# A change to a kernel

A Trainium2 kernel in raw Bass. Each change is traced through the code before it is run; then its result is given, and at the end why.

## The inputs

From the reference program:

~~~python
kernel_name = 'mk_hybrid_d1_jaxref_r8_6f90a3'
~~~

The reference program's inputs, by name, type and shape:

~~~text
L0_attn_a_x: float32 [4, 1024, 128]
L0_attn_a_w_attn: float32 [256, 128]
L0_attn_a_b_attn: float32 [256]
L0_attn_a_w_k2: float32 [128, 128]
L0_attn_a_b_k2: float32 [128]
L0_attn_a_w_proj: float32 [128, 128]
L0_attn_a_b_proj: float32 [128]
L0_attn_b_W_in: float32 [128, 512]
L0_attn_b_conv_w: float32 [256, 1, 4]
L0_attn_b_conv_b: float32 [256]
L0_attn_b_W_x: float32 [256, 96]
L0_attn_b_W_dt: float32 [64, 256]
L0_attn_b_b_dt: float32 [256]
L0_attn_b_A_log: float32 [256, 16]
L0_attn_b_D: float32 [256]
L0_attn_b_W_out: float32 [256, 128]
L0_ffn_sw1: float32 [128, 256]
L0_ffn_sw2: float32 [128, 256]
L0_ffn_sw3: float32 [256, 128]
L0_ffn_ew1: float32 [8, 128, 256]
L0_ffn_ew2: float32 [8, 128, 256]
L0_ffn_ew3: float32 [8, 256, 128]
L0_ffn_rw: float32 [128, 8]
L0_ffn_rb: float32 [8]
~~~

## The kernel

This version passes the check below. Parts that the changes do not touch are left out, as marked.

~~~python
from contextlib import ExitStack
import concourse.bass as bass
from concourse import mybir
ALU = mybir.AluOpType
ACT = mybir.ActivationFunctionType
AX = mybir.AxisListType
F32 = mybir.dt.float32
BF16 = mybir.dt.bfloat16
I32 = mybir.dt.int32
P = 128
B, T, D = 4, 1024, 128
N = B * T
HEADS, HD = 16, 8
GH = 4
GPB = HEADS // GH
# ... lines 16 to 22 left out
EPS = 1e-5
MINUS = -1e30
UNIT = 512
UPT = UNIT // P
ds = bass.ds
class Mem:
    def __init__(self, nc, ctx, stage):
        self.nc, self.ctx, self.stage, self.sems = nc, ctx, stage, []
    def sb(self, name, shape, dt=F32):
        return self.ctx.enter_context(self.nc.sbuf_tensor(f"{self.stage}_{name}", shape, dt))
    def ps(self, name, shape, dt=F32):
        return self.ctx.enter_context(self.nc.psum_tensor(f"{self.stage}_{name}", shape, dt))
    def sem(self, name):
        self.sems.append(self.ctx.enter_context(self.nc.semaphore(f"{self.stage}_{name}")))
        return self.sems[-1]
# ... lines 38 to 43 left out
    def pair(self, name):
        return [self.sem(f"{name}{k}") for k in range(2)]
class Turns:
    def __init__(self, eng, name, strides, room=4, first=0):
        self.eng = eng
        self.kept = {s: eng.alloc_register(f"{name}_turn_x{s}") for s in strides}
        self.scratch = [eng.alloc_register(f"{name}_value{n}") for n in range(room)]
        self.held = {}
        for s, r in self.kept.items():
            eng.reg_mov(r, s * first)
    def step(self):
        self.held = {}
        for s, r in self.kept.items():
            self.eng.reg_add(r, r, s)
    def at(self, stride, c):
        if c == 0:
            return self.kept[stride]
        if (stride, c) in self.held:
            return self.held[stride, c]
        if len(self.held) == len(self.scratch):
            r = self.held.pop(next(iter(self.held)))
        else:
            r = self.scratch[len(self.held)]
        self.held[stride, c] = r
        self.eng.reg_add(r, self.kept[stride], c)
        return r
class Linear:
    def __init__(self, turns, i, a=1, b=0):
        self.turns, self.i, self.a, self.b = turns, i, a, b
    def __mul__(self, n):
        return Linear(self.turns, self.i, self.a * n, self.b * n)
    def __add__(self, n):
        return Linear(self.turns, self.i, self.a, self.b + n)
    def __sub__(self, n):
        return self + -n
def now(v):
    return v.turns.at(v.a, v.b) if isinstance(v, Linear) else v
def constants(nc, m, dram):
    c = {}
    c["ident"] = m.sb("ident", [P, P])
# ... lines 84 to 89 left out
    filled, made, zero_stored = m.sem("filled"), m.sem("made"), m.sem("zero_stored")
# ... lines 91 to 128 left out
        stats = m.sb("stats", [P, UPT, 6])
        mv = [m.sb(f"mv{k}", [P, UPT, 2]) for k in range(2)]
        veps = m.sb("veps", [P, UPT])
        power = m.sb("power", [P, UPT])
        rstd = [m.sb(f"rstd{k}", [P, UPT]) for k in range(2)]
        xn = [m.sb(f"xn{k}", [P, UPT, D]) for k in range(2)]
        vp = [m.sb(f"vp{k}", [P, UPT, HEADS, HD + 1]) for k in range(2)]
        xnT = [m.sb(f"xnT{k}", [P, UNIT]) for k in range(2)]
# ... lines 137 to 144 left out
        veps_ready, passed = m.pair("veps"), m.sem("passed")
        x_loaded, stat, mean, rstd_ready, xn_ready = (m.pair(n) for n in ("x_loaded", "stat", "mean", "rstd", "xn_ready"))
        vp_ready, xT_made, xT_ready, mm_done = (m.pair(n) for n in ("vp_ready", "xT_made", "xT_ready", "mm_done"))
# ... lines 148 to 150 left out
        def unit_of(t, i, k):
            at = ds(i * T + k * UNIT, UNIT) if not isinstance(i, int) else slice(i * T + k * UNIT, i * T + (k + 1) * UNIT)
            return t[at, :].rearrange("(j p) d -> p j d", p=P)
        def ahead(i, k):
            return (i, 1) if k == 0 else (i + 1, 0)
# ... lines 156 to 164 left out
                def stores(i, k, more):
                    sp.wait_ge(xn_ready[k], i * UPT + UPT)
                    sp.dma_start(unit_of(dram["xn"], i, k), xn[k][:]).then_inc(xn_stored[k], 16)
                    if more:
                        sp.dma_start(x[k][:], unit_of(a["x"], i + 1, k)).then_inc(x_loaded[k], 16)
                    sp.wait_ge(vp_ready[k], i + 1)
                    sp.dma_start(unit_of(dram["vp"], i, k), vp[k][:].rearrange("p j h d -> p j (h d)")).then_inc(vp_stored[k], 16)
# ... lines 172 to 251 left out
                    turned = nc.tensor.transpose(psw[:, j * P:(j + 1) * P], wrow[:, j, :], c["ident"][:])
# ... lines 253 to 264 left out
                            turned = nc.tensor.transpose(psx[k][:, j * P:(j + 1) * P], xn[k][:, j, :], c["ident"][:])
# ... lines 266 to 318 left out
                def rstd_of(i, k):
                    pool.wait_ge(mean[k], i * UPT + UPT)
                    if not isinstance(i, int) or i + k:
                        pool.wait_ge(rstd_ready[1 - k], i + k)
                    pool.wait_ge(xn_ready[k], i * UPT)
                    pool.sem_inc(passed, 1)
                    nc.gpsimd.tensor_scalar(veps[:], mv[k][:, :, 1], EPS, 1.0, ALU.add, ALU.mult).then_inc(veps_ready[k], 1)
                    pool.wait_ge(veps_ready[k], i + 1)
                    nc.gpsimd.tensor_tensor(rstd[k][:], veps[:], power[:], ALU.pow).then_inc(rstd_ready[k], 1)
# ... lines 328 to 339 left out
QW = 512
# ... lines 341 to 347 left out
    at = max(j * P, ch * QW)
# ... lines 349 to 386 left out
def attention(nc, dram, c):
    with ExitStack() as ctx:
# ... lines 389 to 405 left out
        ps_o = [m.ps(f"ps_o{ch}", [P, QW]) for ch in range(2)]
        filled, passed, ones_ready, ones_stored = (m.sem(n) for n in ("filled", "passed", "ones_ready", "ones_st"))
# ... lines 408 to 486 left out
                done = nc.tensor.transpose(ps_o[ch][:, b * P:(b + 1) * P], o[ch][:, b * P:(b + 1) * P], c["ident"][:])
# ... lines 488 to 586 left out
        def pool_group(pool, g, k, nxt, loads):
            for d, u in enumerate(DIAGONALS):
                pool.wait_ge(prob_done, now(g * SPG + (ENDS[u] + 1)))
                pool.sem_inc(passed, 1)
                nc.gpsimd.affine_select(out=prob[u % RING][:, :, 0:P], in_=prob[u % RING][:, :, 0:P], compare_op=ALU.is_ge, fill=0.0,
                                        base=0, pattern=[[0, GH], [1, P]], channel_multiplier=-1).then_inc(masked, 1)
# ... lines 593 to 705 left out
def memory(nc, dram, c, a):
    with ExitStack() as ctx:
# ... lines 708 to 724 left out
        y_loaded, v_loaded, ka_loaded, qa_loaded, x_loaded = (m.sem(n) for n in ("y_ld", "v_ld", "ka_ld", "qa_ld", "x_ld"))
# ... lines 726 to 729 left out
        p_done, xb_ready, x1_ready, x1_stored, passed = (m.sem(n) for n in ("p_done", "xb_ready", "x1_ready", "x1_st", "passed"))
# ... lines 731 to 774 left out
        with nc.Block() as block:
# ... lines 776 to 800 left out
                nc.tensor.transpose(ps_t[:, 0:P], wrow[:], c["ident"][:]).then_inc(w_turned, 1)
# ... lines 802 to 809 left out
                        done = nc.tensor.transpose(ps_t[:, b * P:(b + 1) * P], kaT[:, b * P:(b + 1) * P], c["ident"][:])
# ... lines 811 to 819 left out
                                done = nc.tensor.transpose(ps_t[:, b * P:(b + 1) * P], yt[:, b, :], c["ident"][:])
# ... lines 821 to 837 left out
            def _(dve):
# ... lines 839 to 846 left out
                with dve.Fori(0, B) as turn:
# ... lines 848 to 861 left out
                    for half in range(2):
# ... lines 863 to 865 left out
                        nc.vector.tensor_tensor(x1[:, half * HALF:(half + 1) * HALF, :], ps_p[:], xb[:, half * HALF:(half + 1) * HALF, :],
                                                ALU.add).then_inc(x1_ready, 1)
                    turns.step()
            @block.scalar
            def _(act):
                def batch(i, turn):
                    act.wait_ge(ka_turned, now(i * 1 + 1))
                    act.wait_ge(state_done, now(i * 7))
                    nc.scalar.activation(ka[:].rearrange("p j n -> p (j n)"), ps_t[:], ACT.Copy).then_inc(ka_ready, 1)
                    act.wait_ge(y_turned, now(i * 1 + 1))
                    act.wait_ge(p_done, now(i * 2))
                    nc.scalar.activation(yT[:], ps_t[:], ACT.Copy).then_inc(yT_ready, 1)
# ... lines 878 to 883 left out
                    for hg in range(GPB):
                        for half in range(2):
                            act.wait_ge(y_done, now(i * 32 + (hg * BLK + (half + 1) * HALF)))
                            nc.scalar.activation(ymT[:, hg, half * HALF * P:(half + 1) * HALF * P],
                                                 ps_y[half][:].rearrange("p j n -> p (j n)"), ACT.Copy).then_inc(ym_ready, 1)
# ... lines 889 to 894 left out
                turns = Turns(act, "mem_act", MEM_STRIDES, first=1)
                with act.Fori(1, B) as turn:
                    batch(Linear(turns, turn), turn)
                    turns.step()
                act.wait_ge(x1_stored, B * 32)
            @block.gpsimd
            def _(pool):
                pool.wait_ge(bias_ready, 1)
                with pool.Fori(0, B) as i:
                    pool.wait_ge(x_loaded, i * 16 + 16)
                    pool.wait_ge(x1_ready, i * 2)
                    nc.gpsimd.tensor_tensor(xb[:], x[:], bias2[:].unsqueeze(1).broadcast_to([P, BLK, P]), ALU.add).then_inc(xb_ready, 1)
        m.clear()
EXPERTS, HIDDEN, TOP = 8, 256, 2
HC = HIDDEN // P
TILES_IN = N // P
SUB = 2
ROWS = SUB * P
TILES_EX = TOP * N // ROWS + EXPERTS
REGION = N + ROWS
EW = 2 * HIDDEN + HC * D
IDLE = EXPERTS * REGION
FULL = TOP * N // ROWS
ROWS_EX = IDLE + (TILES_EX - FULL) * ROWS
PADS = EXPERTS + TILES_EX - FULL
XROW = D + 2
# ... lines 921 to 931 stand in the diff
    with ExitStack() as ctx:
        m = Mem(nc, ctx, stage)
        w = m.sb("w", [P, EXPERTS, EW])
        count = m.sb("count", [P, EXPERTS])
        base = m.sb("base", [P, N // P, D]) if dst is not None else None
        base_loaded = m.sem("base_ld")
        t = table_memory(m)
        w_loaded = m.sem("w_ld")
        route(nc, dram, c, a, stage + "r", src, w, w_loaded, count, t)
        run_experts(nc, dram, c, stage + "e", w, w_loaded, t, base, base_loaded)
        if dst is not None:
            join(nc, dram, stage + "j", dst, base, base_loaded)
        m.clear()
def route(nc, dram, c, a, stage, src, w, w_loaded, count, t):
    with ExitStack() as ctx:
        m = Mem(nc, ctx, stage)
# ... lines 948 to 959 stand in the diff
        number = m.sb("number", [P, UPT, EXPERTS])
        region = m.sb("region", [P, EXPERTS])
        gap = m.sb("gap", [P, TOP, UPT])
        tanh = m.sb("tanh", [P, TOP, UPT])
# ... lines 964 to 970 stand in the diff
        zeros = m.sb("zeros", [P, PADS * SUB, XROW])
        counti = m.sb("counti", [1, EXPERTS], I32)
        ps_x, ps_r = m.ps("ps_x", [P, UNIT]), m.ps("ps_r", [P, UPT, EXPERTS])
# ... lines 974 to 1257 stand in the diff
                               allow_small_or_imprecise_dtypes=True).then_inc(made, 1)
# ... lines 1259 to 1275 stand in the diff
    one = [1, TILES_EX]
    t = {n: m.sb(n, [P, EXPERTS]) for n in ("tiles", "ends", "starts", "onesv")}
    t["tilesi"] = m.sb("tilesi", [P, EXPERTS], I32)
    t.update({n: m.sb(n, tab) for n in ("tile", "enum", "begun", "over", "mine", "rows")})
    t.update({n: m.sb(n, one) for n in ("eid", "first", "idle")})
    t.update({n: m.sb(n, one, I32) for n in ("at_expert", "firsti")})
    return t
def make_table(nc, dve, t, count, step_dve, tabled):
    tiles, tilesi, ends, starts, onesv = t["tiles"], t["tilesi"], t["ends"], t["starts"], t["onesv"]
    tile, enum, begun, over, mine, rows, idle = (t[n] for n in ("tile", "enum", "begun", "over", "mine", "rows", "idle"))
    eid, first, at_expert, firsti = t["eid"], t["first"], t["at_expert"], t["firsti"]
    steps = 0
    def did(done):
        nonlocal steps
        steps += 1
        done.then_inc(step_dve, 1)
        dve.wait_ge(step_dve, steps)
    did(nc.vector.tensor_scalar(tiles[:], count[:], float(ROWS - 1), None, ALU.add))
    did(nc.vector.tensor_copy(tilesi[:], tiles[:]))
    did(nc.vector.tensor_scalar(tilesi[:], tilesi[:], ROWS.bit_length() - 1, None, ALU.arith_shift_right))
    did(nc.vector.tensor_copy(tiles[:], tilesi[:]))
    did(nc.vector.tensor_tensor_scan(ends[:], onesv[:], tiles[:], 0.0, ALU.mult, ALU.add))
    did(nc.vector.tensor_tensor(starts[:], ends[:], tiles[:], ALU.subtract))
    wide = [1, TILES_EX, EXPERTS]
# ... lines 1300 to 1305 left out
    nc.vector.tensor_copy(at_expert[:], eid[:]).then_inc(tabled, 1)
# ... lines 1307 to 1311 left out
    nc.vector.tensor_copy(firsti[:], first[:]).then_inc(tabled, 1)
def run_experts(nc, dram, c, stage, w, w_loaded, t, base, base_loaded):
    with ExitStack() as ctx:
# ... lines 1315 to 1319 left out
        act1 = [m.sb(f"act{q}", [P, HC, ROWS]) for q in range(2)]
        hid = [m.sb(f"hid{q}", [P, HC, ROWS]) for q in range(2)]
        out = [m.sb(f"out{q}", [P, SUB, D]) for q in range(OUTS)]
        ps_x = [m.ps(f"ps_x{q}", [P, UNIT]) for q in range(2)]
        ps_h = [[m.ps(f"ps_h{n}{q}", [P, HC, ROWS]) for q in range(2)] for n in range(2)]
        ps_o = [m.ps(f"ps_o{q}", [P, UPT, D]) for q in range(2)]
        step, passed = m.sem("step"), m.sem("passed")
        loaded = [m.sem(f"loaded{q}") for q in range(AHEAD)]
        sent = dram[stage + "_sent"]
        x_made, xT_ready, h1_done, h2_done, act_ready, hid_ready = (m.sem(n) for n in ("x_made", "xT", "h1_done", "h2_done", "act", "hid"))
        o_done, out_ready, w12_ready = m.sem("o_done"), m.sem("out"), m.sem("w12")
# ... lines 1331 to 1346 left out
        with nc.Block() as block:
# ... lines 1348 to 1410 left out
                            done = nc.tensor.transpose(ps_x[q % 2][:, j * P:(j + 1) * P], x[q][:, j, 0:D], c["ident"][:])
# ... lines 1412 to 1414 left out
            def _(act):
                turns = Turns(act, stage + "_act", EXPERT_STRIDES, first=1)
                def body(i, at, q, on):
                    s = i * AHEAD + q
                    if on[2]:
# ... lines 1420 to 1424 left out
                        for j in range(SUB):
                            nc.scalar.activation(out[tq % OUTS][:, j, :], ps_o[z][:, j, :], ACT.Copy,
                                                 scale=x[tq][:, j, GATE:GATE + 1]).then_inc(out_ready, 1)
# ... lines 1428 to 1433 left out
                    if on[0]:
# ... lines 1435 to 1437 left out
                        nc.scalar.activation(xT[q % 2][:], ps_x[q % 2][:, 0:ROWS], ACT.Copy).then_inc(xT_ready, 1)
                pipeline(body, turns, act, [0, 1, 3])
            @block.gpsimd
            def _(pool):
                turns = Turns(pool, stage + "_pool", sorted(set(EXPERT_STRIDES + [SUB * AHEAD])), first=1)
                def body(i, at, q, on):
                    s = i * AHEAD + q
                    for j in range(SUB):
                        pool.wait_ge(out_ready, now(s * SUB + (j + 1)))
                        pool.sem_inc(passed, 1)
                        nc.gpsimd.indirect_dma_start(dram["ey"], bass.IndirectOffsetOnAxis(ap=x[q][:, j, TOKEN:TOKEN + 1].bitcast(I32), axis=0),
                                                     out[q % OUTS][:, j, :], None).then_inc(sent[q], 16)
                pipeline(body, turns, pool, [0])
                for q in range(AHEAD):
                    pool.wait_ge(sent[q], TILES_EX // AHEAD * SUB * 16)
        m.clear()
def join(nc, dram, stage, dst, base, base_loaded):
    with ExitStack() as ctx:
# ... lines 1456 to 1461 left out
        both_ready, out_ready, stored = m.sem("both"), m.sem("out"), m.sem("stored")
        def unit_of(t, u):
            return t[u * UNIT:(u + 1) * UNIT, :].rearrange("(j p) d -> p j d", p=P)
        def wide(t):
            return t.rearrange("p (j d) -> p j d", d=D)
        with nc.Block() as block:
            @block.sync
            def _(sp):
                for u in range(units):
                    sp.dma_start(wide(y[0][:, u, :]), unit_of(dram["ey"], u)).then_inc(y_loaded[u], 16)
                for u in range(units):
                    sp.wait_ge(out_ready, u + 1)
                    sp.dma_start(unit_of(dst, u), wide(out[u][:])).then_inc(stored, 16)
                sp.wait_ge(stored, units * 16)
            @block.scalar
            def _(act):
                for u in range(units):
                    act.dma_start(wide(y[1][:, u, :]), unit_of(dram["ey"][N:, :], u)).then_inc(y_loaded[u], 16)
            @block.vector
            def _(dve):
                dve.wait_ge(base_loaded, 16)
                for u in range(units):
                    dve.wait_ge(y_loaded[u], 32)
                    nc.vector.tensor_tensor(both[u % 2][:], y[0][:, u, :], y[1][:, u, :], ALU.add).then_inc(both_ready, 1)
                    dve.wait_ge(both_ready, u + 1)
                    nc.vector.tensor_tensor(out[u][:], both[u % 2][:], base[:, u * UPT:(u + 1) * UPT, :].rearrange("p j d -> p (j d)"),
                                            ALU.add).then_inc(out_ready, 1)
        m.clear()
def routing_scratch(nc, m, dram, stages):
# ... lines 1491 to 1497 stand in the diff
BC = 2 * STATES
NS = STATES * CH
ITEMS = 9
AT = {2: [0], 3: [1], 4: [2], 5: [3], 6: [4], 7: [5, 6], 8: [7], 9: [8, 9], 10: [10, 11], 11: [12], 12: [13], 13: [14], 14: [15]}
FINISH_AT, OUT_AT = 2, 3
LAG = 2
SCAN_STRIDES = sorted({1, 2, 4, 16, 48, STATES, NS, ITEMS, UPT})
def scan(nc, dram, c, a, kept, dst):
    with ExitStack() as ctx:
        m = Mem(nc, ctx, "ssm")
        win, wconv = m.sb("win", [P, 2 * INNER]), m.sb("wconv", [P, TAPS, INNER])
        half = [m.sb(f"half{n}", [P, UPT, D]) for n in range(TOP)]
        src = [dram["base"], dram["ey"][0:N, :], dram["ey"][N:TOP * N, :]]
# ... lines 1511 to 1513 left out
        wdt, wout = m.sb("wdt", [DT_RANK, INNER]), m.sb("wout", [P, CH, D])
        pick = m.sb("pick", [P, BC, P], BF16)
        x = [m.sb(f"x{k}", [P, UPT, D]) for k in range(2)]
        stats, mv = m.sb("stats", [P, UPT, 6]), m.sb("mv", [P, UPT, 2])
        veps, power, rstd = m.sb("veps", [P, UPT]), m.sb("power", [P, UPT]), m.sb("rstd", [P, UPT])
        xn, xr = m.sb("xn", [P, UPT, D]), m.sb("xr", [P, UPT, D])
        xnT = [m.sb(f"xnT{k}", [P, TAPS - 1 + UNIT]) for k in range(2)]
# ... lines 1521 to 1539 left out
        w_loaded, w_ready, filled, passed, passed_sp, a_ready = (m.sem(n) for n in ("w_ld", "w_ready", "filled", "passed", "passed_sp", "a_ready"))
        x_loaded, stat, mean, veps_ready, rstd_ready, xn_ready = (m.pair(n) for n in ("x_ld", "stat", "mean", "veps", "rstd", "xn"))
        item_done, item_free, gated_ready = (m.pair(n) for n in ("item_done", "item_free", "gated"))
        halo, xr_loaded = m.sem("halo"), m.pair("xr_ld")
# ... lines 1544 to 1548 left out
        yd_ready, yg_ready, o_done, out_ready, out_stored = (m.pair(n) for n in ("yd", "yg", "o_done", "out", "out_st"))
# ... lines 1550 to 1560 left out
                done = nc.tensor.transpose(ps_m[:, j * P:(j + 1) * P], xn[:, j, :], c["ident"][:])
# ... lines 1562 to 1707 left out
                nc.tensor.matmul(ps_y[ch][:], c["ident"][:], hc[ch][r % 2][:], start=r == 0, stop=r == STATES - 1).then_inc(y_done[k], 1)
# ... lines 1709 to 1782 left out
        def unit_of(t, i, k):
            at = i * T + k * UNIT
            return t[slice(at, at + UNIT) if isinstance(at, int) else ds(at, UNIT), :].rearrange("(j p) d -> p j d", p=P)
# ... lines 1786 to 1948 left out
    dram = {"xn": scratch("xn_dram", (N + 1, D)), "vp": scratch("vp_dram", (N, HEADS * (HD + 1))),
            "fT": scratch("fT_dram", (2, P, N)), "parts": scratch("parts_dram", (4 * PARTS, B, P, T), BF16),
            "yar": scratch("yar_dram", (16, T, 32)), "x1": scratch("x1_dram", (N, D))}
    x2, x3 = scratch("x2_dram", (N, D)), scratch("x3_dram", (N, D))
    experts = {"sw1": sw1, "sw2": sw2, "sw3": sw3, "ew1": ew1, "ew2": ew2, "ew3": ew3, "rw": rw, "rb": rb}
# ... lines 1954 to 1986 left out
~~~

## The check

Each version is built for the chip and then run in the instruction-level simulator with its race detector on. The run must end, and the outputs must be finite and agree with the reference within bounds. A version can fail by a data race, a semaphore race, a deadlock, NaN or inf, wrong values, a read of memory that it has not written, or a refusal by the build. The simulator fills memory that was never written with NaN and refuses most reads of bytes that still belong to an earlier tile.

## Change 1, to the kernel above

~~~diff
--- before.py
+++ after.py
@@ -921,11 +921,10 @@
 TOKEN, GATE = D, D + 1
 PADROW = TOP * N
 AHEAD = 8
-OUTS = 4
-ROUTE_STRIDES = [2, 4, 8, 16, 32, 128]
+OUTS = 8
+UNITS_IN = N // UNIT
+DEEP = 4
 EXPERT_STRIDES = [AHEAD, 16, SUB * 16]
-def unit_no(i, k):
-    return slice(i * 2 + k, i * 2 + k + 1) if isinstance(i, int) else ds(i * 2 + k, 1)
 def past(s, n):
     return not isinstance(s, int) or s >= n
 def ffn(nc, dram, c, a, stage, src, dst):
@@ -948,12 +947,12 @@
         sw1, sw3 = m.sb("sw1", [P, 2, HIDDEN]), m.sb("sw3", [P, HC, D])
         rw, rb = m.sb("rw", [P, EXPERTS]), m.sb("rb", [P, EXPERTS])
         ones, before = m.sb("ones", [P, P], BF16), m.sb("before", [P, P], BF16)
-        x = [m.sb(f"x{k}", [P, UPT, D]) for k in range(2)]
-        xr = [m.sb(f"xr{k}", [P, UPT, D]) for k in range(2)]
+        x = [m.sb(f"x{k}", [P, UPT, D]) for k in range(DEEP)]
         stats, mv = m.sb("stats", [P, UPT, 6]), [m.sb(f"mv{k}", [P, UPT, 2]) for k in range(2)]
-        veps, power, rstd = m.sb("veps", [P, UPT]), m.sb("power", [P, UPT]), [m.sb(f"rstd{k}", [P, UPT]) for k in range(2)]
-        xn = [m.sb(f"xn{k}", [P, TOP, UPT, XROW]) for k in range(2)]
-        ids = m.sb("ids", [P, TOP, 2 * B * UPT], I32)
+        rstd = [m.sb(f"rstd{k}", [P, UPT]) for k in range(2)]
+        veps, power = [m.sb(f"veps{k}", [P, UPT]) for k in range(2)], m.sb("power", [P, UPT])
+        xn = [m.sb(f"xn{k}", [P, TOP, UPT, XROW]) for k in range(DEEP)]
+        ids = m.sb("ids", [P, TOP, UNITS_IN * UPT], I32)
         xnT = [m.sb(f"xnT{k}", [P, UNIT]) for k in range(2)]
         logits, top = m.sb("logits", [P, UPT, EXPERTS]), m.sb("top", [P, UPT, EXPERTS])
         index, order = m.sb("index", [P, UPT, EXPERTS], mybir.dt.uint32), m.sb("order", [P, UPT, EXPERTS])
@@ -964,7 +963,7 @@
         pick = m.sb("pick", [P, TOP, UPT, EXPERTS])
         chosen = m.sb("chosen", [P, UPT + 1, EXPERTS], BF16)
         row, rows = m.sb("row", [P, UPT, EXPERTS]), m.sb("rows", [P, TOP, UPT, EXPERTS])
-        rowf, pos = m.sb("rowf", [P, TOP, UPT]), [m.sb(f"pos{k}", [P, TOP, UPT], I32) for k in range(2)]
+        rowf, pos = m.sb("rowf", [P, TOP, UPT]), [m.sb(f"pos{k}", [P, TOP, UPT], I32) for k in range(DEEP)]
         act1 = [m.sb(f"act{h}", [P, UNIT]) for h in range(HC)]
         hid = [m.sb(f"hid{h}", [P, UNIT]) for h in range(HC)]
         base = [m.sb(f"base{k}", [P, UPT, D]) for k in range(2)]
@@ -974,284 +973,266 @@
         ps_k = m.ps("ps_k", [P, UPT + 1, EXPERTS])
         ps_h = [[m.ps(f"ps_h{w}{h}", [P, UNIT]) for h in range(HC)] for w in range(2)]
         ps_o = m.ps("ps_o", [P, UPT, D])
-        s_loaded, ready, passed, counted = m.sem("s_ld"), m.sem("ready"), m.sem("passed"), m.sem("counted")
-        x_loaded, xr_loaded, xT_made, stored = m.pair("x_ld"), m.pair("xr_ld"), m.sem("xT_made"), m.pair("stored")
-        stat, mean, veps_ready, rstd_ready, xn_ready = (m.sem(n) for n in ("stat", "mean", "veps", "rstd", "xn"))
+        s_loaded, ready, counted = m.sem("s_ld"), m.sem("ready"), m.sem("counted")
+        x_loaded, stored = [m.sem(f"x_ld{k}") for k in range(DEEP)], m.pair("stored")
+        stat, mean, veps_ready, rstd_ready, xn_ready, xT_made = (m.sem(n) for n in ("stat", "mean", "veps", "rstd", "xn", "xT_made"))
         xT_ready, r_done, logits_ready, top_ready, index_ready, order_ready = (m.sem(n) for n in ("xT", "r_done", "logits", "top", "index", "order"))
         gap_ready, tanh_ready, gate_ready, pick_ready, chosen_ready = (m.sem(n) for n in ("gap", "tanh", "gate", "pick", "chosen"))
         ranked, row_ready, rows_ready, rowf_ready, pos_ready, count_ready = (m.sem(n) for n in ("ranked", "row", "rows", "rowf", "pos", "count"))
         h_done, act_ready, hid_ready, o_done, base_ready = (m.sem(n) for n in ("h_done", "act", "hid", "o_done", "base"))
-        pads_stored, twin_ready, id_ready = m.sem("pads"), m.sem("twin"), m.sem("id")
-        made, step_dve, tabled = m.sem("made"), m.sem("step_dve"), m.sem("tabled")
-        scattered = dram[stage + "_sent"]
-        def unit_of(t, i, k):
-            at = ds(i * T + k * UNIT, UNIT) if not isinstance(i, int) else slice(i * T + k * UNIT, i * T + (k + 1) * UNIT)
-            return t[at, :].rearrange("(j p) d -> p j d", p=P)
-        def ahead(i, k):
-            return (i, 1) if k == 0 else (i + 1, 0)
-        def mean_dve(dve, i, k):
-            u = i * 2 + k
-            dve.wait_ge(x_loaded[k], now(i * 16 + 16))
-            dve.wait_ge(mean, now(u * UPT))
+        pads_stored, twin_ready, id_ready = m.pair("pads"), m.sem("twin"), m.sem("id")
+        made, step_dve, tabled, passed = m.sem("made"), m.sem("step_dve"), m.sem("tabled"), m.sem("passed")
+        sent = dram[stage + "_sent"]
+        def unit_of(t, u):
+            return t[u * UNIT:(u + 1) * UNIT, :].rearrange("(j p) d -> p j d", p=P)
+        def turns_of(u):
+            return u // DEEP
+        def mean_dve(dve, u):
+            k = u % DEEP
+            dve.wait_ge(x_loaded[k], turns_of(u) * 16 + 16)
+            dve.wait_ge(mean, u * UPT)
+            if u >= 2:
+                dve.wait_ge(xn_ready, (u - 1) * UPT)
             for j in range(UPT):
                 nc.vector.bn_stats(stats[:, j, :], x[k][:, j, :]).then_inc(stat, 1)
-            dve.wait_ge(stat, now(u * UPT + UPT))
-            dve.sem_inc(passed, 1)
+            dve.wait_ge(stat, u * UPT + UPT)
             for j in range(UPT):
-                nc.vector.bn_aggr(mv[k][:, j, :], stats[:, j, :]).then_inc(mean, 1)
-        def norm_dve(dve, i, k):
-            u = i * 2 + k
-            dve.wait_ge(rstd_ready, now(u + 1))
-            dve.wait_ge(scattered[k], now(i * 128))
-            dve.wait_ge(xT_made, now(u * 1))
+                nc.vector.bn_aggr(mv[u % 2][:, j, :], stats[:, j, :]).then_inc(mean, 1)
+            dve.wait_ge(mean, u * UPT + UPT)
+            if u >= 2:
+                dve.wait_ge(rstd_ready, u - 1)
+            nc.vector.tensor_scalar(veps[u % 2][:], mv[u % 2][:, :, 1], EPS, None, ALU.add).then_inc(veps_ready, 1)
+        def norm_dve(dve, u):
+            k = u % DEEP
+            dve.wait_ge(rstd_ready, u + 1)
+            if u >= DEEP:
+                dve.wait_ge(sent[k], turns_of(u) * (TOP * UPT * 16))
+                dve.wait_ge(xT_made, u - DEEP + 1)
             for j in range(UPT):
-                nc.vector.tensor_scalar(xn[k][:, 0, j, 0:D], x[k][:, j, :], mv[k][:, j, 0:1], rstd[k][:, j:j + 1],
+                nc.vector.tensor_scalar(xn[k][:, 0, j, 0:D], x[k][:, j, :], mv[u % 2][:, j, 0:1], rstd[u % 2][:, j:j + 1],
                                         ALU.subtract, ALU.mult).then_inc(xn_ready, 1)
-        def choose_dve(dve, i, k):
-            u = i * 2 + k
-            dve.wait_ge(r_done, now(u + 1))
+        def choose_dve(dve, u):
+            dve.wait_ge(r_done, u + 1)
             nc.vector.tensor_tensor(logits[:], ps_r[:], rb[:].unsqueeze(1).broadcast_to([P, UPT, EXPERTS]), ALU.add).then_inc(logits_ready, 1)
-            dve.wait_ge(logits_ready, now(u + 1))
-            dve.sem_inc(passed, 1)
+            dve.wait_ge(logits_ready, u + 1)
             for j in range(UPT):
                 nc.vector.max(top[:, j, :], logits[:, j, :]).then_inc(top_ready, 1)
-            dve.wait_ge(top_ready, now(u * UPT + UPT))
-            dve.sem_inc(passed, 1)
+            dve.wait_ge(top_ready, u * UPT + UPT)
             for j in range(UPT):
                 nc.vector.max_index(index[:, j, :], top[:, j, :], logits[:, j, :]).then_inc(index_ready, 1)
-            dve.wait_ge(tanh_ready, now(u * 1))
+            dve.wait_ge(tanh_ready, u)
             for n in range(TOP):
                 nc.vector.tensor_tensor(gap[:, n, :], top[:, :, n], top[:, :, 1 - n], ALU.subtract).then_inc(gap_ready, 1)
-            dve.wait_ge(index_ready, now(u * UPT + UPT))
+            dve.wait_ge(index_ready, u * UPT + UPT)
             nc.vector.tensor_copy(order[:], index[:]).then_inc(order_ready, 1)
-            dve.wait_ge(order_ready, now(u + 1))
-            dve.wait_ge(chosen_ready, now(u * 1))
+            dve.wait_ge(order_ready, u + 1)
+            dve.wait_ge(chosen_ready, u)
             for n in range(TOP):
                 nc.vector.tensor_tensor(pick[:, n], number[:], order[:, :, n:n + 1].broadcast_to([P, UPT, EXPERTS]), ALU.is_equal).then_inc(pick_ready, 1)
-            dve.wait_ge(pick_ready, now(u * 2 + 2))
-            dve.wait_ge(ranked, now(u * 1))
+            dve.wait_ge(pick_ready, u * 2 + 2)
+            dve.wait_ge(ranked, u)
             nc.vector.tensor_tensor(chosen[:, 0:UPT, :], pick[:, 0], pick[:, 1], ALU.add).then_inc(chosen_ready, 1)
-        def place_dve(dve, i, k, turn):
-            u = i * 2 + k
-            at = (turn * 2 + k) * UPT
-            nc.vector.tensor_copy(xn[k][:, :, :, TOKEN].bitcast(I32),
-                                  ids[:, :, slice(at, at + UPT) if isinstance(at, int) else ds(at, UPT)]).then_inc(id_ready, 1)
-            dve.wait_ge(tanh_ready, now(u + 1))
-            nc.vector.tensor_scalar(xn[k][:, :, :, GATE], tanh[:], 0.5, 0.5, ALU.mult, ALU.add).then_inc(gate_ready, 1)
-            dve.wait_ge(ranked, now(u + 1))
-            dve.wait_ge(count_ready, now(u * 1))
+        def place_dve(dve, u):
+            k = u % DEEP
+            dve.wait_ge(ranked, u + 1)
+            dve.wait_ge(count_ready, u)
             nc.vector.tensor_tensor(row[:], ps_k[:, 0:UPT, :], count[:].unsqueeze(1).broadcast_to([P, UPT, EXPERTS]), ALU.add).then_inc(row_ready, 1)
-            dve.wait_ge(row_ready, now(u + 1))
+            dve.wait_ge(row_ready, u + 1)
             nc.vector.tensor_tensor(count[:], count[:], ps_k[:, UPT, :], ALU.add).then_inc(count_ready, 1)
             for n in range(TOP):
                 nc.vector.tensor_tensor(rows[:, n], pick[:, n], row[:], ALU.mult).then_inc(rows_ready, 1)
-            dve.wait_ge(rows_ready, now(u * 2 + 2))
+            dve.wait_ge(rows_ready, u * 2 + 2)
             nc.vector.tensor_reduce(rowf[:], rows[:], AX.X, ALU.add).then_inc(rowf_ready, 1)
-            dve.wait_ge(rowf_ready, now(u + 1))
-            dve.wait_ge(scattered[k], now(i * 128))
+            dve.wait_ge(rowf_ready, u + 1)
             nc.vector.tensor_copy(pos[k][:], rowf[:]).then_inc(pos_ready, 1)
-        def share_dve(dve, i, k):
-            u = i * 2 + k
-            for h in range(HC):
-                dve.wait_ge(act_ready, now(u * 2 + h + 1))
-                dve.wait_ge(o_done, now(u * 1))
-                nc.vector.tensor_tensor(hid[h][:], act1[h][:], ps_h[1][h][:], ALU.mult).then_inc(hid_ready, 1)
-        def base_dve(dve, i, k):
-            u = i * 2 + k
-            dve.wait_ge(o_done, now(u + 1))
-            dve.wait_ge(stored[k], now(i * 16))
-            dve.wait_ge(xr_loaded[k], now(i * 16 + 16))
-            nc.vector.tensor_tensor(base[k][:], ps_o[:], xr[k][:], ALU.add).then_inc(base_ready, 1)
-        def turn_pe(i, k):
-            u = i * 2 + k
-            nc.tensor.wait_ge(xn_ready, now(u * UPT + UPT))
-            nc.tensor.wait_ge(xT_ready, now(u * 1))
+        def label_dve(dve, u):
+            k = u % DEEP
+            nc.vector.tensor_copy(xn[k][:, :, :, TOKEN].bitcast(I32), ids[:, :, u * UPT:(u + 1) * UPT]).then_inc(id_ready, 1)
+            dve.wait_ge(tanh_ready, u + 1)
+            nc.vector.tensor_scalar(xn[k][:, :, :, GATE], tanh[:], 0.5, 0.5, ALU.mult, ALU.add).then_inc(gate_ready, 1)
+        def share_dve(dve, u, h):
+            dve.wait_ge(act_ready, u * HC + h + 1)
+            dve.wait_ge(h_done, u * 2 * HC + 2 * h + 2)
+            dve.wait_ge(o_done, u)
+            nc.vector.tensor_tensor(hid[h][:], act1[h][:], ps_h[1][h][:], ALU.mult).then_inc(hid_ready, 1)
+        def base_dve(dve, u):
+            dve.wait_ge(o_done, u + 1)
+            if u >= 2:
+                dve.wait_ge(stored[u % 2], u // 2 * 16)
+            nc.vector.tensor_tensor(base[u % 2][:], ps_o[:], x[u % DEEP][:], ALU.add).then_inc(base_ready, 1)
+        def turn_pe(u):
+            nc.tensor.wait_ge(xn_ready, u * UPT + UPT)
+            nc.tensor.wait_ge(xT_ready, u)
             for j in range(UPT):
-                done = nc.tensor.transpose(ps_x[:, j * P:(j + 1) * P], xn[k][:, 0, j, 0:D], c["ident"][:])
+                done = nc.tensor.transpose(ps_x[:, j * P:(j + 1) * P], xn[u % DEEP][:, 0, j, 0:D], c["ident"][:])
             done.then_inc(xT_made, 1)
-            nc.tensor.wait_ge(xT_ready, now(u + 1))
-            nc.tensor.wait_ge(logits_ready, now(u * 1))
+        def logits_pe(u):
+            nc.tensor.wait_ge(xT_ready, u + 1)
+            nc.tensor.wait_ge(logits_ready, u)
             for j in range(UPT):
-                done = nc.tensor.matmul(ps_r[:, j, :], xnT[k][:, j * P:(j + 1) * P], rw[:], start=True, stop=True)
+                done = nc.tensor.matmul(ps_r[:, j, :], xnT[u % 2][:, j * P:(j + 1) * P], rw[:], start=True, stop=True)
             done.then_inc(r_done, 1)
-        def share_pe(i, k):
-            u = i * 2 + k
-            nc.tensor.wait_ge(hid_ready, now(u * 2))
-            for h in range(HC):
-                for w in range(2):
-                    nc.tensor.matmul(ps_h[w][h][:], sw1[:, w, h * P:(h + 1) * P], xnT[k][:], start=True, stop=True).then_inc(h_done, 1)
-        def rank_pe(i, k):
-            u = i * 2 + k
-            nc.tensor.wait_ge(chosen_ready, now(u + 1))
-            nc.tensor.wait_ge(count_ready, now(u * 1))
+        def share_pe(u, h):
+            nc.tensor.wait_ge(xT_ready, u + 1)
+            nc.tensor.wait_ge(hid_ready, max((u - 1) * HC + h + 1, 0))
+            for w in range(2):
+                nc.tensor.matmul(ps_h[w][h][:], sw1[:, w, h * P:(h + 1) * P], xnT[u % 2][:], start=True, stop=True).then_inc(h_done, 1)
+        def rank_pe(u):
+            nc.tensor.wait_ge(chosen_ready, u + 1)
+            nc.tensor.wait_ge(count_ready, u)
             nc.tensor.matmul(ps_k[:], before[:], chosen[:], start=True, stop=True)
             for j in range(UPT):
                 done = nc.tensor.matmul(ps_k[:, j + 1:, :], ones[:], chosen[:, j:j + 1, :].broadcast_to([P, UPT - j, EXPERTS]),
                                         start=False, stop=True, skip_group_check=True)
             done.then_inc(ranked, 1)
-        def back_pe(i, k):
-            u = i * 2 + k
-            nc.tensor.wait_ge(hid_ready, now(u * 2 + 2))
-            nc.tensor.wait_ge(base_ready, now(u * 1))
+        def back_pe(u):
+            nc.tensor.wait_ge(hid_ready, u * HC + HC)
+            nc.tensor.wait_ge(base_ready, u)
             for j in range(UPT):
                 for h in range(HC):
                     done = nc.tensor.matmul(ps_o[:, j, :], hid[h][:, j * P:(j + 1) * P], sw3[:, h, :], start=h == 0, stop=h == HC - 1)
             done.then_inc(o_done, 1)
+        def turned_act(act, u):
+            act.wait_ge(xT_made, u + 1)
+            if u >= 2:
+                act.wait_ge(h_done, (u - 1) * 2 * HC)
+                act.wait_ge(r_done, u - 1)
+            nc.scalar.activation(xnT[u % 2][:], ps_x[:], ACT.Copy).then_inc(xT_ready, 1)
+        def twin_act(act, u):
+            k = u % DEEP
+            act.wait_ge(xn_ready, u * UPT + UPT)
+            nc.scalar.activation(xn[k][:, 1, :, 0:D], xn[k][:, 0, :, 0:D], ACT.Copy).then_inc(twin_ready, 1)
+        def silu_act(act, u, h):
+            act.wait_ge(h_done, u * 2 * HC + 2 * h + 1)
+            act.wait_ge(hid_ready, max((u - 1) * HC + h + 1, 0))
+            nc.scalar.activation(act1[h][:], ps_h[0][h][:], ACT.Silu).then_inc(act_ready, 1)
+        def tanh_act(act, u):
+            act.wait_ge(gap_ready, u * 2 + 2)
+            act.wait_ge(gate_ready, u)
+            nc.scalar.activation(tanh[:], gap[:], ACT.Tanh, scale=0.5).then_inc(tanh_ready, 1)
+        def pads(eng, sem, experts):
+            for e in experts:
+                n = eng.value_load(counti[0:1, e:e + 1], min_val=0, max_val=N)
+                eng.dma_start(dram["ex"][ds(n + e * REGION, ROWS), :].rearrange("(j p) d -> p j d", p=P),
+                              zeros[:, e * SUB:(e + 1) * SUB, :]).then_inc(sem, 16)
         with nc.Block() as block:
             @block.sync
             def _(sp):
-                for k in range(2):
-                    sp.dma_start(x[k][:], unit_of(src, 0, k)).then_inc(x_loaded[k], 16)
+                sp.dma_start(x[0][:], unit_of(src, 0)).then_inc(x_loaded[0], 16)
                 sp.dma_start(rw[:], a["rw"]).then_inc(s_loaded, 16)
                 sp.dma_start(rb[:], a["rb"].rearrange("(o n) -> o n", o=1).broadcast_to([P, EXPERTS])).then_inc(s_loaded, 16)
+                sp.dma_start(x[1][:], unit_of(src, 1)).then_inc(x_loaded[1], 16)
                 for h, n in enumerate(("sw1", "sw2")):
                     sp.dma_start(sw1[:, h, :], a[n]).then_inc(s_loaded, 16)
                 sp.dma_start(sw3[:], a["sw3"].rearrange("(h p) n -> p h n", p=P)).then_inc(s_loaded, 16)
+                for u in range(2, DEEP):
+                    sp.dma_start(x[u][:], unit_of(src, u)).then_inc(x_loaded[u], 16)
                 for h, n in enumerate(("ew1", "ew2")):
                     sp.dma_start(w[:, :, h * HIDDEN:(h + 1) * HIDDEN], a[n].rearrange("e p n -> p e n")).then_inc(w_loaded, 16)
                 for h in range(HC):
                     sp.dma_start(w[:, :, 2 * HIDDEN + h * D:2 * HIDDEN + (h + 1) * D],
                                  a["ew3"][:, h * P:(h + 1) * P, :].rearrange("e p n -> p e n")).then_inc(w_loaded, 16)
-                def stores(i, k, more):
-                    if more:
-                        sp.wait_ge(xn_ready, i * 8 + (k + 1) * UPT)
-                        sp.dma_start(x[k][:], unit_of(src, i + 1, k)).then_inc(x_loaded[k], 16)
-                    sp.wait_ge(base_ready, i * 2 + k + 1)
-                    sp.dma_start(unit_of(dram["base"], i, k), base[k][:]).then_inc(stored[k], 16)
-                    if more:
-                        sp.dma_start(xr[k][:], unit_of(src, i + 1, k)).then_inc(xr_loaded[k], 16)
+                sp.wait_ge(ready, 7)
+                sp.dma_start(dram["ex"][IDLE:ROWS_EX, :].rearrange("(j p) d -> p j d", p=P), zeros[:, EXPERTS * SUB:, :]).then_inc(pads_stored[0], 16)
+                for u in range(UNITS_IN):
+                    sp.wait_ge(base_ready, u + 1)
+                    sp.dma_start(unit_of(dram["base"], u), base[u % 2][:]).then_inc(stored[u % 2], 16)
+                    if u + DEEP < UNITS_IN:
+                        sp.dma_start(x[u % DEEP][:], unit_of(src, u + DEEP)).then_inc(x_loaded[u % DEEP], 16)
+                sp.wait_ge(counted, 1)
+                pads(sp, pads_stored[0], range(0, EXPERTS, 2))
+                sp.wait_ge(pads_stored[0], (EXPERTS // 2 + 1) * 16)
                 for k in range(2):
-                    sp.dma_start(xr[k][:], unit_of(src, 0, k)).then_inc(xr_loaded[k], 16)
-                sp.wait_ge(ready, 7)
-                sp.dma_start(dram["ex"][IDLE:ROWS_EX, :].rearrange("(j p) d -> p j d", p=P), zeros[:, EXPERTS * SUB:, :]).then_inc(pads_stored, 16)
-                with sp.Fori(0, B - 1) as i:
-                    for k in range(2):
-                        stores(i, k, True)
-                for k in range(2):
-                    stores(B - 1, k, False)
-                sp.wait_ge(counted, 1)
-                for e in range(EXPERTS):
-                    n = sp.value_load(counti[0:1, e:e + 1], min_val=0, max_val=N)
-                    sp.dma_start(dram["ex"][ds(n + e * REGION, ROWS), :].rearrange("(j p) d -> p j d", p=P),
-                                 zeros[:, e * SUB:(e + 1) * SUB, :]).then_inc(pads_stored, 16)
-                sp.wait_ge(pads_stored, (EXPERTS + 1) * 16)
-                for k in range(2):
-                    sp.wait_ge(stored[k], B * 16)
+                    sp.wait_ge(stored[k], UNITS_IN // 2 * 16)
             @block.tensor
             def _(pe):
                 pe.wait_ge(s_loaded, 5 * 16)
                 pe.wait_ge(ready, 10)
-                turns = Turns(pe, stage + "_pe", ROUTE_STRIDES)
-                def unit(i, k, more):
-                    share_pe(i, k)
-                    rank_pe(i, k)
-                    back_pe(i, k)
-                    if more:
-                        turn_pe(*ahead(i, k))
-                turn_pe(0, 0)
-                with pe.Fori(0, B - 1) as turn:
-                    i = Linear(turns, turn)
-                    for k in range(2):
-                        unit(i, k, True)
-                    turns.step()
-                for k in range(2):
-                    unit(B - 1, k, k == 0)
+                turn_pe(0)
+                logits_pe(0)
+                rank_pe(0)
+                for u in range(1, UNITS_IN + 1):
+                    if u < UNITS_IN:
+                        turn_pe(u)
+                    share_pe(u - 1, 0)
+                    if u < UNITS_IN:
+                        logits_pe(u)
+                    share_pe(u - 1, 1)
+                    if u < UNITS_IN:
+                        rank_pe(u)
+                    back_pe(u - 1)
             @block.vector
             def _(dve):
+                mean_dve(dve, 0)
+                norm_dve(dve, 0)
                 dve.wait_ge(s_loaded, 5 * 16)
                 dve.wait_ge(ready, 7)
                 nc.vector.tensor_copy(before[:], c["strict"][:, 0, :]).then_inc(ready, 1)
                 for free in (region, count):
                     nc.vector.tensor_scalar(free[:], number[:, 0, :], float(REGION), None, ALU.mult).then_inc(ready, 1)
                 dve.wait_ge(ready, 10)
-                turns = Turns(dve, stage + "_dve", ROUTE_STRIDES)
-                for k in range(2):
-                    mean_dve(dve, 0, k)
-                norm_dve(dve, 0, 0)
-                def unit(i, k, turn, more, most):
-                    choose_dve(dve, i, k)
-                    if most:
-                        mean_dve(dve, i + 1, k)
-                    share_dve(dve, i, k)
-                    place_dve(dve, i, k, turn)
-                    if more:
-                        norm_dve(dve, *ahead(i, k))
-                    base_dve(dve, i, k)
-                with dve.Fori(0, B - 1) as turn:
-                    i = Linear(turns, turn)
-                    for k in range(2):
-                        unit(i, k, turn, True, True)
-                    turns.step()
-                for k in range(2):
-                    unit(B - 1, k, B - 1, k == 0, False)
-                dve.wait_ge(count_ready, 2 * B)
-                nc.vector.tensor_tensor(count[:], count[:], region[:], ALU.subtract).then_inc(count_ready, 1)
-                dve.wait_ge(count_ready, 2 * B + 1)
-                nc.vector.tensor_copy(counti[:], count[0:1, :]).then_inc(counted, 1)
+                mean_dve(dve, 1)
+                choose_dve(dve, 0)
+                norm_dve(dve, 1)
+                place_dve(dve, 0)
+                label_dve(dve, 0)
+                for u in range(1, UNITS_IN + 1):
+                    if u + 1 < UNITS_IN:
+                        mean_dve(dve, u + 1)
+                    if u < UNITS_IN:
+                        choose_dve(dve, u)
+                    share_dve(dve, u - 1, 0)
+                    if u < UNITS_IN:
+                        place_dve(dve, u)
+                    share_dve(dve, u - 1, 1)
+                    if u < UNITS_IN:
+                        label_dve(dve, u)
+                    else:
+                        dve.wait_ge(count_ready, UNITS_IN)
+                        nc.vector.tensor_tensor(count[:], count[:], region[:], ALU.subtract).then_inc(count_ready, 1)
+                        dve.wait_ge(count_ready, UNITS_IN + 1)
+                        nc.vector.tensor_copy(counti[:], count[0:1, :]).then_inc(counted, 1)
+                    if u + 1 < UNITS_IN:
+                        norm_dve(dve, u + 1)
+                    base_dve(dve, u - 1)
                 dve.wait_ge(made, 4)
                 make_table(nc, dve, t, count, step_dve, tabled)
             @block.scalar
             def _(act):
-                turns = Turns(act, stage + "_act", ROUTE_STRIDES)
-                def turn_act(i, k):
-                    act.wait_ge(xT_made, now(i * 2 + (k + 1)))
-                    act.wait_ge(h_done, now(i * 8))
-                    nc.scalar.activation(xnT[k][:], ps_x[:], ACT.Copy).then_inc(xT_ready, 1)
-                    act.wait_ge(xn_ready, now((i * 2 + k) * UPT + UPT))
-                    nc.scalar.activation(xn[k][:, 1, :, 0:D], xn[k][:, 0, :, 0:D], ACT.Copy).then_inc(twin_ready, 1)
-                def unit(i, k, more):
-                    u = i * 2 + k
+                turned_act(act, 0)
+                twin_act(act, 0)
+                tanh_act(act, 0)
+                for u in range(1, UNITS_IN + 1):
+                    if u < UNITS_IN:
+                        turned_act(act, u)
+                        twin_act(act, u)
                     for h in range(HC):
-                        act.wait_ge(h_done, now(u * UPT + (2 * h + 2)))
-                        act.wait_ge(hid_ready, now(u * 2))
-                        nc.scalar.activation(act1[h][:], ps_h[0][h][:], ACT.Silu).then_inc(act_ready, 1)
-                    act.wait_ge(gap_ready, now(u * 2 + 2))
-                    act.wait_ge(gate_ready, now(u * 1))
-                    nc.scalar.activation(tanh[:], gap[:], ACT.Tanh, scale=0.5).then_inc(tanh_ready, 1)
-                    if more:
-                        turn_act(*ahead(i, k))
-                turn_act(0, 0)
-                with act.Fori(0, B - 1) as turn:
-                    i = Linear(turns, turn)
-                    for k in range(2):
-                        unit(i, k, True)
-                    turns.step()
-                for k in range(2):
-                    unit(B - 1, k, k == 0)
+                        silu_act(act, u - 1, h)
+                    if u < UNITS_IN:
+                        tanh_act(act, u)
+                act.wait_ge(counted, 1)
+                pads(act, pads_stored[1], range(1, EXPERTS, 2))
+                act.wait_ge(pads_stored[1], EXPERTS // 2 * 16)
             @block.gpsimd
             def _(pool):
                 nc.gpsimd.memset(power[:], -0.5).then_inc(ready, 1)
                 nc.gpsimd.memset(ones[:], 1.0).then_inc(ready, 1)
-                nc.gpsimd.memset(zeros[:], 0.0).then_inc(ready, 1)
                 nc.gpsimd.memset(chosen[:], 0.0).then_inc(ready, 1)
                 nc.gpsimd.iota(number[:], pattern=[[0, UPT], [1, EXPERTS]], base=0, channel_multiplier=0,
                                allow_small_or_imprecise_dtypes=True).then_inc(ready, 1)
-                nc.gpsimd.iota(ids[:], pattern=[[N, TOP], [P, 2 * B * UPT]], base=0, channel_multiplier=1).then_inc(ready, 1)
+                nc.gpsimd.iota(ids[:], pattern=[[N, TOP], [P, UNITS_IN * UPT]], base=0, channel_multiplier=1).then_inc(ready, 1)
+                def rstd_of(u):
+                    pool.wait_ge(veps_ready, u + 1)
+                    if u >= 2:
+                        pool.wait_ge(xn_ready, (u - 1) * UPT)
+                    pool.sem_inc(passed, 1)
+                    nc.gpsimd.tensor_tensor(rstd[u % 2][:], veps[u % 2][:], power[:], ALU.pow).then_inc(rstd_ready, 1)
+                pool.wait_ge(ready, 1)
+                for u in range(2):
+                    rstd_of(u)
+                nc.gpsimd.memset(zeros[:], 0.0).then_inc(ready, 1)
                 pool.wait_ge(ready, 6)
                 nc.gpsimd.iota(zeros[:, :, TOKEN].bitcast(I32), pattern=[[P, PADS * SUB]], base=PADROW, channel_multiplier=1).then_inc(ready, 1)
-                def rstd_of(i, k):
-                    u = i * 2 + k
-                    pool.wait_ge(mean, now(u * UPT + UPT))
-                    pool.wait_ge(rstd_ready, now(u * 1))
-                    if past(i, 1):
-                        pool.wait_ge(xn_ready, now((u + -1) * UPT))
-                    pool.sem_inc(passed, 1)
-                    nc.gpsimd.tensor_scalar(veps[:], mv[k][:, :, 1], EPS, 1.0, ALU.add, ALU.mult).then_inc(veps_ready, 1)
-                    pool.wait_ge(veps_ready, now(u + 1))
-                    nc.gpsimd.tensor_tensor(rstd[k][:], veps[:], power[:], ALU.pow).then_inc(rstd_ready, 1)
-                def send(u, k):
-                    pool.wait_ge(pos_ready, now(u + 1))
-                    pool.wait_ge(xn_ready, now(u * UPT + UPT))
-                    pool.wait_ge(twin_ready, now(u + 1))
-                    pool.wait_ge(id_ready, now(u + 1))
-                    pool.wait_ge(gate_ready, now(u + 1))
-                    pool.sem_inc(passed, 1)
-                    for n in range(TOP):
-                        for j in range(UPT):
-                            nc.gpsimd.indirect_dma_start(dram["ex"], bass.IndirectOffsetOnAxis(ap=pos[k][:, n, j:j + 1], axis=0),
-                                                         xn[k][:, n, j, :], None).then_inc(scattered[k], 16)
-                for k in range(2):
-                    rstd_of(0, k)
                 nc.gpsimd.iota(t["tile"][:], pattern=[[1, TILES_EX], [0, EXPERTS]], base=0, channel_multiplier=0,
                                allow_small_or_imprecise_dtypes=True).then_inc(made, 1)
                 nc.gpsimd.iota(t["enum"][:], pattern=[[0, TILES_EX], [1, EXPERTS]], base=0, channel_multiplier=0,
@@ -1259,17 +1240,22 @@
                 nc.gpsimd.memset(t["onesv"][:], 1.0).then_inc(made, 1)
                 nc.gpsimd.iota(t["idle"][:], pattern=[[ROWS, TILES_EX]], base=IDLE - FULL * ROWS, channel_multiplier=0,
                                allow_small_or_imprecise_dtypes=True).then_inc(made, 1)
-                turns = Turns(pool, stage + "_pool", ROUTE_STRIDES)
-                with pool.Fori(0, B - 1) as turn:
-                    i = Linear(turns, turn)
-                    for k in range(2):
-                        rstd_of(i + 1, k)
-                        send(i * 2 + k, k)
-                    turns.step()
-                for k in range(2):
-                    send(2 * B - 2 + k, k)
-                for k in range(2):
-                    pool.wait_ge(scattered[k], B * 128)
+                for u in range(UNITS_IN):
+                    k = u % DEEP
+                    if u + 1 < UNITS_IN and u:
+                        rstd_of(u + 1)
+                    pool.wait_ge(xn_ready, u * UPT + UPT)
+                    pool.wait_ge(twin_ready, u + 1)
+                    pool.wait_ge(id_ready, u + 1)
+                    pool.wait_ge(gate_ready, u + 1)
+                    pool.wait_ge(pos_ready, u + 1)
+                    pool.sem_inc(passed, 1)
+                    for n in range(TOP):
+                        for j in range(UPT):
+                            nc.gpsimd.indirect_dma_start(dram["ex"], bass.IndirectOffsetOnAxis(ap=pos[k][:, n, j:j + 1], axis=0),
+                                                         xn[k][:, n, j, :], None).then_inc(sent[k], 16)
+                for k in range(DEEP):
+                    pool.wait_ge(sent[k], UNITS_IN // DEEP * TOP * UPT * 16)
         m.clear()
 def table_memory(m):
     tab = [1, TILES_EX, EXPERTS]
@@ -1491,7 +1477,7 @@
     for name, shape, dt in (("ex", (ROWS_EX, XROW), F32), ("ey", (PADROW + PADS * ROWS, D), F32), ("base", (N, D), F32)):
         dram[name] = nc.dram_tensor(f"{name}_dram", shape, dt).ap()
     for stage in stages:
-        dram[stage + "r_sent"] = m.pair(stage + "_sent")
+        dram[stage + "r_sent"] = [m.sem(f"{stage}_sent{k}") for k in range(DEEP)]
         dram[stage + "e_sent"] = [m.sem(f"{stage}_out{q}") for q in range(AHEAD)]
 INNER, STATES, TAPS, DT_RANK = 256, 16, 4, 64
 CH = INNER // P
~~~

### Trace

1. Hunks in order.
   - Constants: `OUTS` goes from 4 to 8, `UNITS_IN = N // UNIT` = 4096/512 = 8, `DEEP = 4`; `ROUTE_STRIDES` and `unit_no` go.
   - Buffers: `x`, `xn` and `pos` become four slots, `xr` goes, `veps` becomes two slots, `ids` is sized by `UNITS_IN`.
   - Semaphores: `x_loaded` becomes four, `pads_stored` a pair, `scattered` becomes `sent`.
   - Helpers: indexed by plain integer `u`; `veps` moves from Pool to DVE; the PE and ACT helpers are split.
   - Engine blocks: the loops are unrolled, pads are split between SP and ACT, and Pool's start-up is reordered.
   - Last hunk: `dram[stage + "r_sent"]` has `DEEP` semaphores.

2. Space. `xn` grows by two slots of 2·4·130·4 = 4160 bytes per partition; `x` gains 2·2048 bytes while `xr` gives back 2·2048. `out` gains 4·1024 bytes in `run_experts`. The largest printed persistent tiles are `w` at 24 KiB and `base` at 16 KiB, so the growth of about 12 KiB is small beside the roughly 208 KiB usable. The full total cannot be formed from the printed lines.

3. x slots. Does the reload of `x[0]` for unit 4 overtake a reader? The store loop waits `base_ready, u + 1` before `sp.dma_start(x[u % DEEP][:], unit_of(src, u + DEEP))`. `base_dve(0)` is the last reader of `x[0]`; it waits on `o_done`, which follows `hid_ready`, `h_done`, `xT_ready` and `xn_ready`, so the norm is done too. `mean_dve(4)` runs in DVE trip u = 3, while `base_dve(0)` ran at the end of trip 1. No cycle arises there, and `x_loaded[0]` reaches 32 from two loads that are ordered.

4. xn slots. `norm_dve(4)` waits `sent[0]` at 1·(2·4·16) = 128, exactly the eight scatters of unit 0, and `xT_made` at 1. The ACT twin copy of unit 0 is covered because the scatters wait on `twin_ready`. Unit 4's scatters wait on its own `xn_ready`, after that norm, so two units never share a `sent` count. The final wait is 8//4·2·4·16 = 256 per slot, matching two units.

5. The mv, veps and rstd pairs. `mean_dve(2)` waits `xn_ready` at 4, so norm 0 has read `mv[0]`; its veps write waits `rstd_ready` at 1. `rstd_of(2)` waits `xn_ready` at 4. These reuses are ordered. `veps` is read on Pool after `pool.wait_ge(veps_ready, u + 1)`, and the only increment of `veps_ready` is the last line of `mean_dve`.

6. Start-up on Pool, by hand. Memsets of `power`, `ones` and `chosen`, then iotas of `number` and `ids`, give `ready` 5. `pool.wait_ge(ready, 1)` passes. `for u in range(2): rstd_of(u)` follows. Only after both calls come `nc.gpsimd.memset(zeros[:], 0.0).then_inc(ready, 1)` (6) and the `zeros` iota (7). `rstd_of(0)` needs `veps_ready` 1; `rstd_of(1)` needs `veps_ready` 2.

7. Start-up on DVE, by hand. `mean_dve(dve, 0)` waits for the first load and raises `veps_ready` to 1. `norm_dve(dve, 0)` waits `rstd_ready` 1, which Pool's `rstd_of(0)` supplies. Next stand `dve.wait_ge(s_loaded, 5 * 16)`, met by five SP loads, and `dve.wait_ge(ready, 7)`. After that come three DVE increments, `dve.wait_ge(ready, 10)`, and only then `mean_dve(dve, 1)`.

8. Can `ready` reach 7 before `mean_dve(1)`? Its increments are the five in step 6, the two `zeros` ones behind `rstd_of(1)`, and the three on DVE behind the wait itself. No SP, PE or ACT line increments it. So DVE stands at `ready` = 5 wanting 7, and Pool stands in `rstd_of(1)` at `veps_ready` = 1 wanting 2.

9. Could either side get past? Each wait stands in its own engine's stream, ahead of the instruction the other needs. The Trainium skill's PSUM page describes the ScalarE, VectorE and GpSimdE queues as strict FIFO, so the later memset and `bn_stats` do not run ahead. `veps_ready` has no other producer, as step 5 shows. The wait cycle closes: DVE waits for Pool's `zeros`, Pool waits for DVE's unit 1 statistics. In the removed code, both means also came after the wait for 7, but Pool filled `zeros` before either `rstd_of`.

10. The rest of the system then stops. PE has `pe.wait_ge(ready, 10)` and never turns unit 0, so `xT_made` stays 0 and ACT waits in `turned_act(act, 0)`. SP issues the loads and stops at `sp.wait_ge(ready, 7)`. No engine has an alternative producer.

11. Remaining places, briefly. ACT's `pads` reads `counti` and `zeros` after `counted` 1, itself behind DVE's `ready` 7, so those bytes would be written. `pads_stored[0]` totals one idle store plus four pads, 80, and `pads_stored[1]` four, 64; both waits agree. `share_pe(u, h)` waits `hid_ready` (u-1)·2+h+1, covering the earlier reads of `ps_h[0][h]` and `ps_h[1][h]`. `turned_act(2)` waits `h_done` 4 and `r_done` 1 before rewriting `xnT[0]`. `xn` row 1, `TOKEN` and `GATE` are all waited on before the scatters. The waits in `run_experts` that guard `out[tq % OUTS]` are left out.

12. Weighing. The cycle in steps 6 to 9 is met in the first units on every schedule, since it rests on program order and fixed counts alone. Nothing printed ahead of it raises a race, and space does not look close. The forecast is a hang in the first `route`: DVE at `ready` 7 and Pool at `veps_ready` 2.

Verdict before the run: it deadlocks (chance of passing: 3 in 100).

### Result

The version deadlocked.

~~~text
DeadlockException: Deadlock detected!
simulate(): machine quiescent with 10 timeline(s) still parked — deadlock:
  Core 0: PL waits for DVE, DVE waits for PL.
  The program has branches, so an instruction said to be still to come may never run.
  Core 0: PL is stuck at I-7826 (EventSemaphore, just before kernel.py:1229): ffn1r_veps (Sem174) is 1 and must be >= 2. DVE I-7065 (TensorScalarPtr, kernel.py:1004) would add 1, but comes 12 instructions after I-7049, where DVE is stuck; 6 more instructions would add to it.
  Core 0: DVE is stuck at I-7049 (TensorCopy, kernel.py:1170): ffn1r_ready (Sem248) is 5 and must be >= 7. PL I-7828 (Memset, kernel.py:1233) would add 1, but comes 2 instructions after I-7826, where PL is stuck; 4 more instructions would add to it.
  Core 0: PE is stuck at I-6732 (EventSemaphore, just before kernel.py:1067): ffn1r_ready (Sem248) is 5 and must be >= 10. PL I-7828 (Memset, kernel.py:1233) would add 1, but comes 2 instructions after I-7826, where PL is stuck; 4 more instructions would add to it.
  Core 0: ACT is stuck at I-7633 (Activation, kernel.py:1100): ffn1r_xT_made (Sem171) is 0 and must be >= 1. PE I-6736 (Matmult, kernel.py:1067) w
~~~

## Trying a fix

Step 9 of the trace found this cycle: Pool is stuck with `ffn1r_veps` at 1, needing 2 from DVE's `mean_dve(dve, 1)`, while DVE is stuck with `ffn1r_ready` at 5, needing 7 from Pool's `zeros` fills. `mean_dve(dve, 1)` has to precede that wait.

~~~diff
--- before.py
+++ after.py
@@ -1166,4 +1166,5 @@
                 mean_dve(dve, 0)
                 norm_dve(dve, 0)
+                mean_dve(dve, 1)
                 dve.wait_ge(s_loaded, 5 * 16)
                 dve.wait_ge(ready, 7)
@@ -1172,5 +1173,4 @@
                     nc.vector.tensor_scalar(free[:], number[:, 0, :], float(REGION), None, ALU.mult).then_inc(ready, 1)
                 dve.wait_ge(ready, 10)
-                mean_dve(dve, 1)
                 choose_dve(dve, 0)
                 norm_dve(dve, 1)
~~~

`mean_dve(dve, 1)` needs only `x_loaded[1]` at 16, which SP supplies ahead of its own `ready` wait, and `mean` at 4. It raises `veps_ready` to 2, so `rstd_of(1)` passes, `zeros` is filled and `ready` reaches 7, then 10. No count or space total changes. Tracing the following trips by hand finds no second cycle. The remaining risk is a race that the hang hid, or the doubled `OUTS` against left-out waits in `run_experts`. Chance of passing: 85 in 100.

The patched version passed the check.

The run confirms that the cycle is gone and that no count, race or space fault lay behind it; the patched version was not run on a chip. The patch cures the fault. DVE's three constants, and PE's start, now stand behind unit 1's load. The cause's "has to precede" is too strong: filling `zeros` before both `rstd_of` calls would also do. The forecast's "needs only" leaves out DVE's own `stat` and `mean` at 8.

## Why change 1 failed

The rule comes from the code: each engine runs its own stream in order, and a `wait_ge` passes only after enough increments. Before the change, Pool filled `zeros` ahead of either `rstd_of`, so DVE's wait for `ready` at 7 depended on nothing that DVE had yet to do.

A chip would hang as well, since the same semaphore waits stand in the program; the Trainium skill's page on debugging hangs lists unsatisfiable dependencies or semaphore waits as a cause (not run).

The trace in hindsight. The forecast was right, and steps 6 to 10 decided it.

Step 2 is false in "the growth of about 12 KiB": it adds the 8320 bytes of `xn`, which live in `route`, to the 4096 bytes of `out`, which live in `run_experts`. Each has its own `ExitStack`, so the two do not coexist, and the larger growth is about 8 KiB.

Step 11 leaves open the waits guarding `out[tq % OUTS]`, which are in left-out lines. The patched version's pass settles that doubt, and space, for the simulator.

To carry over. When start-up work on one engine is reordered, write out both engines' streams up to the first mutual waits, and check that the increments each wait counts on do not stand behind another wait whose own increments come only after the first wait; the circle may also run through a third engine.
